# Transformer block: causal attention, then a gated GELU MLP

A Trainium2 kernel in raw Bass, and a series of changes to it. Each change is traced through the code, then its result is given.

The kernel runs two phases, each a loop over `NCH` = 8 chunks of 512 tokens, joined by scratch tensors in DRAM. In `attention_phase` TensorE walks the list `order` and fills three rotating banks `fbank` with projections, weighted values and transposed inputs, while `ubank` takes scores and transposed probabilities. ScalarE drains each bank into a high part and VectorE into the remaining low part, counted by `s_full`, `s_hi` and `s_lo`; an entry's position among the fills, from `place`, sets both its bank and its wait values. VectorE and ScalarE do the masked softmax, and GpSimd splits weights and computes the inverse roots for the normalisation. `mlp_phase` keeps the same pattern with `gbank` and `hbank`, two prologue steps ahead of its loop, and reuses bank 2 of each for the transposes of the next chunk.

## The inputs

The reference program's inputs, by name, type and shape:

~~~text
L0_attn_x: float32 [16, 256, 256]
L0_attn_W_Q: float32 [16, 256, 128]
L0_attn_W_K: float32 [16, 256, 128]
L0_attn_W_V: float32 [16, 256, 128]
L0_attn_W_O: float32 [16, 128, 256]
L0_attn_b_Q: float32 [16, 128]
L0_attn_b_K: float32 [16, 128]
L0_attn_b_V: float32 [16, 128]
L0_attn_b_O: float32 [256]
L0_ffn_gate_W_packed: int32 [2048, 128]
L0_ffn_gate_scales: float32 [2048, 8]
L0_ffn_up_W_packed: int32 [2048, 128]
L0_ffn_up_scales: float32 [2048, 8]
L0_ffn_down_W_packed: int32 [256, 1024]
L0_ffn_down_scales: float32 [256, 64]
~~~

## The kernel

This version passes the check below. Parts that the changes do not touch are left out, as marked.

~~~python
import concourse.bass as bass
from concourse import mybir
from contextlib import ExitStack
F32 = mybir.dt.float32
F32R = mybir.dt.float32r
I32 = mybir.dt.int32
F16 = mybir.dt.float16
ALU = mybir.AluOpType
ACT = mybir.ActivationFunctionType
P = 128
D = 256
KT = D // P
HEADS = 16
E = 128
SEQ = 256
CHUNK = 512
TT = CHUNK // P
TOKENS = 16 * SEQ
NCH = TOKENS // CHUNK
HG = 4
EPS = 1e-5
MASKED = -100000.0 * float(E) ** 0.5
SCALE = float(E) ** -0.5
MLP = 2048
NT = MLP // P
BLK = 32
PIECES = 3 * NT
PPS = PIECES // NCH
GELU_C = 0.7978845608028654
GELU_A = 0.044715
class Tally:
    def __init__(self, sem, value=0):
        self.sem, self.value = sem, value
    def add(self, ins, by=1):
        ins.then_inc(self.sem, by)
        self.value += by
        return self.value
PAIRS = [pair for h in range(0, HEADS, HG) for pair in (
# ... lines 39 to 41 left out
def attention_phase(nc, x_v, w_pairs, bq, bk, bv, bo, words_v, scales_v, x1_v, w4_v):
    with ExitStack() as ctx:
        def sb(name, shape, dt=F32):
            return ctx.enter_context(nc.sbuf_tensor(name, shape, dt))
        def sem(name):
            return ctx.enter_context(nc.semaphore(name))
# ... lines 48 to 51 left out
        RAW = 2
        raw = sb("w_raw", [P, RAW, 2, D])
        bias_q = sb("bias_q", [P, HEADS])
        bias_k = sb("bias_k", [P, HEADS])
        bias_v = sb("bias_v", [P, HEADS])
        bias_o = sb("bias_o", [P, D])
        mask = sb("mask", [P, SEQ])
# ... lines 59 to 62 left out
        xn = sb("xn", [P, TT, D])
        xnT = [sb(f"xnT_{s}", [P, KT, CHUNK], F32R) for s in ("hi", "lo")]
        qT = [[sb(f"qT{i}_{s}", [P, CHUNK], F32R) for s in ("hi", "lo")] for i in range(2)]
        kT = [[sb(f"kT{i}_{s}", [P, CHUNK], F32R) for s in ("hi", "lo")] for i in range(2)]
        v = [sb(f"v_{s}", [P, TT, HG * E], F32R) for s in ("hi", "lo")]
        probs = [sb(f"probs{b}", [P, 384]) for b in range(2)]
        pT = [[sb(f"pT{b}_{s}", [P, 384], F32R) for s in ("hi", "lo")] for b in range(2)]
        zT = [sb(f"zT_{s}", [P, CHUNK], F32R) for s in ("hi", "lo")]
        words = sb("words", [P, P], I32)
        spread = sb("spread", [P, P], I32)
        scale = sb("scale", [P, P])
        w4 = sb("w4", [P, 2, P])
        w4_p = [[sb(f"w4_{i}{s}", [P, 2, P], F32R) for s in ("hi", "lo")] for i in range(2)]
        nmax = [[sb(f"nmax{i}{b}", [P, 2]) for b in range(2)] for i in range(2)]
        sums = [[sb(f"sums{i}{b}", [P, 2]) for b in range(2)] for i in range(2)]
        rsum = [sb(f"rsum{b}", [P, 2]) for b in range(2)]
        stats = sb("stats", [P, TT, 6])
        mv = sb("mv", [P, TT, 2])
        var_eps = sb("var_eps", [P, TT])
        rstd = sb("rstd", [P, TT])
        token = sb("token", [P, 2])
        FB, UB = 3, 3
        fbank = [ctx.enter_context(nc.psum_tensor(f"fbank{i}", [P, 512], F32)) for i in range(FB)]
        ubank = [ctx.enter_context(nc.psum_tensor(f"ubank{i}", [P, 512], F32)) for i in range(UB)]
        obank = [ctx.enter_context(nc.psum_tensor(f"obank{i}", [P, 2, D], F32)) for i in range(2)]
        s_w = [sem(f"w_loaded{i}") for i in range(RAW)]
        s_w_split = sem("w_split")
        s_bias = sem("bias_loaded")
        s_words = sem("words_loaded")
        s_w4 = sem("w4_dequantised")
        s_w4_hi = sem("w4_hi")
        s_w4_lo = sem("w4_lo")
        s_w4_stored = sem("w4_stored")
        s_const = sem("const_ready")
        s_x = sem("x_loaded")
        s_xres = sem("x_res_loaded")
        s_res_used = sem("residual_added")
        s_stored = sem("x1_stored")
        s_var = sem("variance_ready")
        s_rstd = sem("rstd_ready")
        s_pool = sem("pool_chain")
        s_xn = sem("xn_ready")
        s_full = sem("full_ready")
        s_hi = sem("full_hi")
        s_lo = sem("full_lo")
        s_scores = sem("scores_ready")
        s_masked = sem("masked_ready")
        s_exp = sem("exp_ready")
        s_probs = sem("probs_ready")
        s_pT = sem("pT_ready")
        s_pT_hi = sem("pT_hi")
        s_pT_lo = sem("pT_lo")
        s_out = sem("out_ready")
        s_out_used = sem("out_evacuated")
        s_dve_held = sem("dve_held")
        s_pool_held = sem("pool_held")
        s_dve = sem("dve_chain")
        parts_of = {"q": wq_p, "k": wk_p, "v": wv_p, "o": wo_p}
        def split_count(kind, h):
            return 1 + [(kind, h) in pair for pair in PAIRS].index(True)
        W4_SLOTS = [5, 6, 7, 11, 12, 13]
        assert len(W4_SLOTS) == PPS
        FPC = 2 * HEADS + HEADS + (HEADS // HG) * TT + KT
        assert FPC % FB == 0
        UPC = 2 * HEADS
        FULL0 = KT + 2
        def step_plan(j):
            plan = [("q", j + 1), ("k", j + 1)]
            if j == HEADS - 2:
                plan += [("xT", kt) for kt in range(KT)]
            plan += [("pT", j)]
            if j % HG == 0:
                plan += [("v", t) for t in range(TT)]
            if j > 0:
                plan += [("out", j - 1)]
            if j < HEADS - 1:
                return plan + [("scores", j + 1), ("z", j)]
            return plan + [("z", j), ("scores", j + 1), ("out", j)]
        FULLS = ("q", "k", "v", "z", "xT")
        order = [(j, what) for j in range(HEADS) for what in step_plan(j)]
        place = {}
        for j, what in order:
            if what[0] in FULLS:
                group = j // HG if what[0] == "v" else 0
                place[what + (group,)] = len(place)
        assert len(place) == FPC
        def full_index(kind, n, group=0):
            return place[(kind, n, group)]
        block = ctx.enter_context(nc.Block())
        @block.sync
        def _(sp):
            sp.dma_start(x_in[:], x_v[:, 0:TT, :]).then_inc(s_x, 16)
            for n in range(len(PAIRS)):
                if n >= RAW:
                    sp.wait_ge(s_w_split, n - RAW + 1)
                sp.dma_start(raw[:, n % RAW], w_pairs[n]).then_inc(s_w[n % RAW], 16)
                if n == RAW - 1:
                    for dst, src in ((bias_q, bq), (bias_k, bk), (bias_v, bv)):
                        sp.dma_start(dst[:], src[:, :]).then_inc(s_bias, 16)
                    sp.dma_start(bias_o[:], bo.partition_broadcast(P)).then_inc(s_bias, 16)
                    sp.dma_start(x_res[:], x_v[:, 0:TT, :]).then_inc(s_xres, 16)
        @block.scalar
        def _(act):
            def split_hi(dst, bank, bias=None):
                if bias is None:
                    return act.activation(dst, bank, ACT.Copy)
                return act.activation(dst, bank, ACT.Identity, bias=bias)
            def full(n, dst, bank, bias=None):
                act.wait_ge(s_full, n + 1)
                split_hi(dst, bank, bias).then_inc(s_hi, 1)
            def exps(u, i, b):
                act.wait_ge(s_masked, u + 1)
                pr = probs[b]
                act.activation(pr[:, 0:P], pr[:, 0:P], ACT.Exp, bias=nmax[i][b][:, 0:1],
                               scale=-1.0, accum_out=sums[i][b][:, 0:1])
                act.activation(pr[:, P:384], pr[:, P:384], ACT.Exp, bias=nmax[i][b][:, 1:2],
                               scale=-1.0, accum_out=sums[i][b][:, 1:2]).then_inc(s_exp, 1)
            for kt in range(KT):
                full(kt, xnT[0][:, kt, :], fbank[kt % FB][:])
# ... lines 182 to 186 left out
            def finish(c):
                act.wait_ge(s_res_used, c + 1)
                act.dma_start(x1_v[:, bass.ds(c * TT, TT), :], xn[:]).then_inc(s_stored, 16)
            def w4_store(n, k):
                act.wait_ge(s_w4_lo, n + 2)
                for part in range(2):
                    act.dma_start(w4_v[part][:, bass.ds(n, 1)],
                                  w4_p[k % 2][part][:].bitcast(F32).unsqueeze(1)).then_inc(s_w4_stored, 16)
            def w4_hi(n, k):
                act.wait_ge(s_w4, n + 1)
                act.wait_ge(s_w4_stored, n * 32 + 32)
                act.activation(w4_p[k % 2][0][:], w4[:], ACT.Copy).then_inc(s_w4_hi, 1)
            def w4_load(n):
                act.dma_start(words[:], words_v[:, bass.ds(n * P, P)]).then_inc(s_words, 16)
                act.dma_start(scale[:], scales_v[:, bass.ds(n * P, P)].unsqueeze(1).broadcast_to(
                    [P // 16, 16, P])).then_inc(s_words, 16)
            with act.Fori(0, NCH) as c:
                for j, what in order:
                    kind, m = what
                    if kind == "q" and j == 0:
                        act.wait_ge(s_xn, c + 1)
                        act.dma_start(x_in[:],
                                      x_v[:, bass.ds((c + 1) * TT, TT), :]).then_inc(s_x, 16)
                    if kind == "q" and j == 6:
                        finish(c)
# ... lines 212 to 228 left out
                    elif kind == "pT":
                        for b in range(2):
                            u = 2 * m + b
                            act.wait_ge(s_pT, c * UPC + (u + 1))
                            split_hi(pT[b][0][:], ubank[u % UB][:, 0:384]).then_inc(s_pT_hi, 1)
                        for k, at in enumerate(W4_SLOTS):
                            if j == at + 2:
# ... lines 236 to 249 left out
        def _(pe):
            def three(out, a, b, start, stop, skip=False):
                nc.tensor.matmul(out, a[0], b[0], start=start, stop=False, skip_group_check=skip)
                nc.tensor.matmul(out, a[0], b[1], start=False, stop=False, skip_group_check=skip)
                return nc.tensor.matmul(out, a[1], b[0], start=False, stop=stop,
                                        skip_group_check=skip)
            def bank_free(n):
                pe.wait_ge(s_lo, n - FB + 1)
            def project(n, bank, w, h, first):
                bank_free(n)
                for kt in range(KT):
                    last = three(bank, [p[:, h, kt, :] for p in w], [p[:, kt, :] for p in xnT],
                                 kt == 0, kt == KT - 1)
                last.then_inc(s_full, 1)
            def transpose_x(n, kt, bank):
                for t in range(TT):
                    last = nc.tensor.transpose(bank[:, t * P:(t + 1) * P],
                                               xn[:, t, kt * P:(kt + 1) * P], ident[:])
                last.then_inc(s_full, 1)
            def scores(i, b, bank):
                q, k = qT[i], kT[i]
                o = b * SEQ
                three(bank[:, 0:P], [p[:, o:o + P] for p in q], [p[:, o:o + P] for p in k],
                      True, True)
                three(bank[:, P:384], [p[:, o + P:o + SEQ] for p in q],
                      [p[:, o:o + SEQ] for p in k], True, True).then_inc(s_scores, 1)
# ... lines 276 to 292 left out
            with pe.Fori(0, NCH) as c:
                base = c * FPC
                for j, what in order:
# ... lines 296 to 301 left out
                    if kind in ("q", "k"):
                        if kind == "q" and m < HEADS:
                            pe.wait_ge(s_w_split, split_count("k", m))
                        if kind == "q" and m == HEADS:
                            pe.wait_ge(s_lo, base + (FULL0 + full_index("xT", KT - 1) + 1))
                        project(n, bank[:], wq_p if kind == "q" else wk_p, h, False)
                    elif kind == "xT":
# ... lines 309 to 312 left out
                    elif kind == "v":
                        if m == 0:
                            pe.wait_ge(s_w_split, split_count("v", j + HG - 1))
                        bank_free(n)
                        for kt in range(KT):
# ... lines 318 to 322 left out
                    elif kind == "scores":
                        pe.wait_ge(s_lo, base + (FULL0 + full_index("k", m) + 1))
                        for b in range(2):
                            u = 2 * m + b
                            if m == HEADS:
                                pe.wait_ge(s_pT_lo, c * UPC + (UPC - 1 + b))
                            elif u >= UB:
                                pe.wait_ge(s_pT_lo, c * UPC + (u - UB + 1))
                            scores(h % 2, b, ubank[(u % UPC) % UB])
                    elif kind == "pT":
                        for b in range(2):
                            u = 2 * m + b
                            bank = ubank[u % UB]
                            pr = probs[b]
                            pe.wait_ge(s_probs, c * UPC + (u + 1))
                            nc.tensor.transpose(bank[:, 0:P], pr[:, 0:P], ident[:])
                            nc.tensor.transpose(bank[:, P:2 * P], pr[:, P:2 * P], ident[:])
                            nc.tensor.transpose(bank[:, 2 * P:384], pr[:, 2 * P:384],
                                                ident[:]).then_inc(s_pT, 1)
                    elif kind == "z":
                        bank_free(n)
                        if m % HG == 0:
                            pe.wait_ge(s_lo, base + (FULL0 + full_index("v", TT - 1, m // HG) + 1))
                        e0 = (m % HG) * E
                        for b in range(2):
                            pe.wait_ge(s_pT_lo, c * UPC + (2 * m + b + 1))
                            o = b * SEQ
                            three(bank[:, o:o + SEQ], [p[:, 2 * b, e0:e0 + E] for p in v],
# ... lines 351 to 355 left out
                    elif kind == "out":
                        pe.wait_ge(s_lo, base + (FULL0 + full_index("z", m) + 1))
                        if m == 0:
                            pe.wait_ge(s_out_used, c + 1)
# ... lines 360 to 368 left out
        def _(dve):
            chain = Tally(s_dve)
            def after(ins, loop=None):
                chain.add(ins)
                dve.wait_ge(s_dve, chain.value if loop is None else loop + chain.value)
            def full(n, dst, hi, bank, bias=None):
                dve.wait_ge(s_hi, n + 1)
                if bias is None:
                    ins = dve.tensor_tensor(dst, bank, hi.bitcast(F32), ALU.subtract)
                else:
                    ins = dve.scalar_tensor_tensor(dst, bank, bias, hi.bitcast(F32),
                                                   ALU.add, ALU.subtract)
                ins.then_inc(s_lo, 1)
            def mask_scores(u, i, b, bank):
                dve.wait_ge(s_scores, u + 1)
                dve.sem_inc(s_dve_held, 1)
                for lo, hi, part in ((0, P, 0), (P, 384, 1)):
                    last = dve.tensor_tensor_reduce(
                        out=probs[b][:, lo:hi], in0=bank[:, lo:hi],
                        in1=mask[:, SEQ - (hi - lo):SEQ], scale=-SCALE, scalar=3.0e38,
                        op0=ALU.add, op1=ALU.min, accum_out=nmax[i][b][:, part:part + 1])
                last.then_inc(s_masked, 1)
            def normalise(u, i, b, loop):
                dve.wait_ge(s_exp, u + 1)
                after(dve.reciprocal(rsum[b][:], sums[i][b][:]), loop)
                for lo, hi, part in ((0, P, 0), (P, 384, 1)):
                    last = dve.tensor_scalar_mul(probs[b][:, lo:hi], probs[b][:, lo:hi],
                                                 rsum[b][:, part:part + 1])
                last.then_inc(s_probs, 1)
            def stats_of(src, t, loop):
                for i in (t, t + 1):
                    last = dve.bn_stats(stats[:, i, :], src[:, i, :])
                after(last, loop)
            def moments():
                dve.sem_inc(s_dve_held, 1)
                for t in range(TT):
                    last = dve.bn_aggr(mv[:, t, :], stats[:, t, :])
                last.then_inc(s_var, 1)
            def standardise(dst, src, t):
                for i in (t, t + 1):
                    last = dve.tensor_scalar(dst[:, i, :], src[:, i, :], mv[:, i, 0:1],
                                             rstd[:, i:i + 1], ALU.subtract, ALU.mult)
                return last
            def finish_x1(part, c, loop):
                if part in (0, 1):
                    stats_of(xn, 2 * part, loop)
                    if part == 1:
                        moments()
                elif part in (2, 3):
                    dve.wait_ge(s_rstd, c * 2 + 2)
                    after(standardise(xn, xn, 2 * (part - 2)), loop)
                elif part == 4:
                    dve.wait_ge(s_xres, c * 16 + 16)
                    dve.tensor_tensor(xn[:], xn[:], x_res[:], ALU.add).then_inc(s_res_used, 1)
            def norm_next_x(part, c, loop):
                if part in (0, 1):
                    dve.wait_ge(s_x, c * 16 + 32)
                    stats_of(x_in, 2 * part, loop)
                    if part == 1:
                        moments()
                elif part in (2, 3):
                    dve.wait_ge(s_rstd, c * 2 + 3)
                    dve.wait_ge(s_stored, c * 16 + 16)
                    last = standardise(xn, x_in, 2 * (part - 2))
                    if part == 3:
                        last.then_inc(s_xn, 1)
            def dequantise(n, loop):
# ... lines 436 to 447 left out
                for r in range(2):
                    last = dve.scalar_tensor_tensor(w4[:, r, :], pair[:, r, :], 16384.0,
                                                    scale[:], ALU.mult, ALU.mult)
                last.then_inc(s_w4, 1)
            dve.memset(token[:, 0:1], 0.0).then_inc(s_out_used, 1)
            dve.wait_ge(s_x, 16)
            for t in (0, 2):
                stats_of(x_in, t, None)
            moments()
            dve.wait_ge(s_rstd, 1)
            for t in (0, 2):
                last = standardise(xn, x_in, t)
            last.then_inc(s_xn, 1)
            for kt in range(KT):
                full(kt, xnT[1][:, kt, :], xnT[0][:, kt, :], fbank[kt % FB][:])
            dve.wait_ge(s_bias, 64)
            full(KT, qT[0][1][:], qT[0][0][:], fbank[KT % FB][:], bias_q[:, 0:1])
            full(KT + 1, kT[0][1][:], kT[0][0][:], fbank[(KT + 1) % FB][:], bias_k[:, 0:1])
            dve.wait_ge(s_const, 3)
            for b in range(2):
                mask_scores(b, 0, b, ubank[b])
            for b in range(2):
                normalise(b, 0, b, None)
            per_step = 2 * HEADS + 6 + 4 * PPS
            start = chain.value
            with dve.Fori(0, NCH) as c:
                base = c * FPC
                loop = c * per_step
                for j, what in order:
                    kind, m = what
                    h = m % HEADS
                    if kind in FULLS:
                        i = full_index(kind, m, j // HG if kind == "v" else 0)
                        bank = fbank[(FULL0 + i) % FB][:]
                        n = base + (FULL0 + i)
                        if kind == "q":
                            full(n, qT[h % 2][1][:], qT[h % 2][0][:], bank, bias_q[:, h:h + 1])
# ... lines 485 to 488 left out
                        elif kind == "z":
# ... lines 490 to 492 left out
                            elif 8 <= j < 12:
                                norm_next_x(j - 8, c, loop)
                            for k, at in enumerate(W4_SLOTS):
                                if j == at:
                                    dequantise(c * PPS + k, loop)
                        else:
                            full(n, xnT[1][:, m, :], xnT[0][:, m, :], bank)
                    elif kind == "pT":
                        for b in range(2):
                            u = 2 * m + b
                            dve.wait_ge(s_pT_hi, c * UPC + (u + 1))
                            dve.tensor_tensor(pT[b][1][:], ubank[u % UB][:, 0:384],
                                              pT[b][0][:].bitcast(F32),
                                              ALU.subtract).then_inc(s_pT_lo, 1)
                    elif kind == "scores":
                        for b in range(2):
                            u = 2 * m + b
                            mask_scores(c * UPC + u, h % 2, b, ubank[(u % UPC) % UB])
                        for b in range(2):
                            normalise(c * UPC + (2 * m + b), h % 2, b, loop)
                dve.wait_ge(s_out, c + 1)
                for i in range(2):
                    last = dve.tensor_tensor(xn[:, 2 * i:2 * i + 2, :], obank[i][:],
                                             bias_o[:].unsqueeze(1).broadcast_to([P, 2, D]),
                                             ALU.add)
                last.then_inc(s_out_used, 1)
                dve.wait_ge(s_out_used, c + 2)
            assert chain.value - start == per_step, (chain.value, start)
            for part in range(5):
                finish_x1(part, NCH, NCH * per_step - per_step)
        @block.gpsimd
        def _(pool):
# ... lines 525 to 528 left out
            pool.affine_select(out=ident[:], in_=ident[:], compare_op=ALU.not_equal, fill=1.0,
                               base=0, pattern=[[-1, P]], channel_multiplier=1).then_inc(s_const, 1)
            pool.affine_select(out=mask[:, P:SEQ], in_=mask[:, P:SEQ], compare_op=ALU.is_ge,
                               fill=MASKED, base=0, pattern=[[-1, P]],
                               channel_multiplier=1).then_inc(s_const, 1)
            pool.wait_ge(s_const, 3)
            chain = Tally(s_pool, 2)
            def roots(count, loop):
                pool.wait_ge(s_var, count)
                pool.sem_inc(s_pool_held, 1)
                chain.add(pool.tensor_scalar(var_eps[:], mv[:, :, 1], EPS, 1.0, ALU.add, ALU.mult))
                pool.wait_ge(s_pool, chain.value if loop is None else loop + chain.value)
                pool.tensor_tensor(rstd[:], var_eps[:], power[:], ALU.pow).then_inc(s_rstd, 1)
            roots(1, None)
            def w4_lo(n, k):
                pool.wait_ge(s_w4_hi, n + 1)
                pool.tensor_tensor(w4_p[k % 2][1][:], w4[:], w4_p[k % 2][0][:].bitcast(F32),
                                   ALU.subtract).then_inc(s_w4_lo, 1)
            pool.memset(token[:, 0:1], 0.0).then_inc(s_w4_lo, 1)
            pool.memset(token[:, 1:2], 0.0).then_inc(s_w4_stored, 32)
            for n, pair in enumerate(PAIRS):
                pool.wait_ge(s_w[n % RAW], 16 * (n // RAW + 1))
                views = []
                for i, (kind, h) in enumerate(pair):
                    src = raw[:, n % RAW, i, :]
                    if kind != "o":
                        src = src.rearrange("p (k e) -> p k e", k=KT)
                    views.append((src, parts_of[kind][0][:, h], parts_of[kind][1][:, h]))
                for src, hi, lo in views:
                    chain.add(pool.tensor_copy(hi, src))
                pool.wait_ge(s_pool, chain.value)
                for src, hi, lo in views:
                    last = pool.tensor_tensor(lo, src, hi.bitcast(F32), ALU.subtract)
                last.then_inc(s_w_split, 1)
                if n == len(PAIRS) // 4 - 1:
                    roots(2, None)
                elif n == len(PAIRS) // 2 - 1:
                    w4_lo(0, 0)
                elif n == 3 * len(PAIRS) // 4 - 1:
                    w4_lo(1, 1)
                    w4_lo(2, 2)
                    roots(3, None)
            for k in range(3, PPS):
                w4_lo(k, k)
            with pool.Fori(1, NCH) as c:
                roots(c * 2 + 2, (c - 1) * 2)
                for k in range(3):
                    w4_lo(c * PPS + k, k)
                roots(c * 2 + 3, (c - 1) * 2)
                for k in range(3, PPS):
                    w4_lo(c * PPS + k, k)
            roots(NCH * 2 + 2, (NCH - 2) * 2)
def mlp_phase(nc, x1_v, w4_v, out_v):
    with ExitStack() as ctx:
        def sb(name, shape, dt=F32):
            return ctx.enter_context(nc.sbuf_tensor(name, shape, dt))
        def sem(name):
            return ctx.enter_context(nc.semaphore(name))
        w4 = [sb(f"w4all_{s}", [P, PIECES, 2, P], F32R) for s in ("hi", "lo")]
        ident = sb("ident2", [P, P])
        power = sb("power2", [P, TT])
        x_in = sb("x1_in", [P, TT, D])
        x_res = sb("x1_res", [P, TT, D])
        xn = sb("x1n", [P, TT, D])
        y = sb("y", [P, TT, D])
        xnT = [sb(f"x1nT_{s}", [P, KT, CHUNK], F32R) for s in ("hi", "lo")]
        sq = [sb(f"sq{i}", [P, CHUNK]) for i in range(2)]
        th = [sb(f"th{i}", [P, CHUNK]) for i in range(2)]
        act_v = [sb(f"inter{i}", [P, CHUNK]) for i in range(2)]
        iT = [[sb(f"iT{i}_{s}", [P, CHUNK], F32R) for s in ("hi", "lo")] for i in range(4)]
        stats = sb("stats2", [P, TT, 6])
        mv = sb("mv2", [P, TT, 2])
# ... lines 601 to 603 left out
        gbank = [ctx.enter_context(nc.psum_tensor(f"gbank{i}", [P, 512], F32)) for i in range(3)]
        hbank = [ctx.enter_context(nc.psum_tensor(f"hbank{i}", [P, 512], F32)) for i in range(3)]
        obank = [ctx.enter_context(nc.psum_tensor(f"dbank{i}", [P, 2, D], F32)) for i in range(2)]
# ... lines 607 to 622 left out
        s_arg = sem("tanh_argument_ready")
        s_tanh = sem("tanh_ready")
        s_inter = sem("inter_ready")
        s_iT_hi = sem("inter_hi")
        s_iT_lo = sem("inter_lo")
        s_down = sem("down_ready")
        s_down_used = sem("down_evacuated")
        s_y = sem("y_ready")
        s_stored = sem("out_stored")
        def slot(j):
            return (j % NT) % 3
        def plan(j):
            if j == NT - 2:
                return [("xT", 0), ("down", j), ("gu", j + 2)]
            return [("gu", j + 2), ("down", j)]
        order = [(j, what) for j in range(NT) for what in plan(j)]
        block = ctx.enter_context(nc.Block())
        @block.sync
        def _(sp):
            sp.dma_start(x_in[:], x1_v[:, 0:TT, :]).then_inc(s_x, 16)
            for q in range(NT // 2):
                for part in range(2):
                    sp.dma_start(w4[part][:, q * 6:q * 6 + 6].bitcast(F32), w4_v[part][:, q * 6:q * 6 + 6]
                                 ).then_inc(s_w4[q], 16)
            sp.dma_start(x_res[:], x1_v[:, 0:TT, :]).then_inc(s_xres, 16)
            def look_ahead(c):
                sp.wait_ge(s_xn, c + 1)
                if c is NCH - 1:
                    sp.dma_start(x_in[:], x1_v[:, 0:TT, :]).then_inc(s_x, 16)
                else:
                    sp.dma_start(x_in[:], x1_v[:, bass.ds((c + 1) * TT, TT), :]).then_inc(s_x, 16)
            def finish(c):
                sp.wait_ge(s_y, c + 1)
                sp.dma_start(out_v[:, bass.ds((c - 1) * TT, TT), :], y[:]).then_inc(s_stored, 16)
            def residual(c):
                sp.dma_start(x_res[:], x1_v[:, bass.ds(c * TT, TT), :]).then_inc(s_xres, 16)
# ... lines 659 to 671 left out
        def _(act):
            def x_hi(kt, count):
                act.wait_ge(s_xT, count)
                act.activation(xnT[0][:, kt, :], (gbank, hbank)[kt][2][:],
                               ACT.Copy).then_inc(s_xT_hi, 1)
            def square(n, j):
                act.wait_ge(s_gu, n + 1)
                act.activation(sq[j % 2][:], gbank[slot(j)][:], ACT.Square).then_inc(s_sq, 1)
            def tanh(n, j):
                act.wait_ge(s_arg, n + 1)
                act.activation(th[j % 2][:], th[j % 2][:], ACT.Tanh,
                               scale=GELU_C * GELU_A).then_inc(s_tanh, 1)
            def inter_hi(n, j):
                act.wait_ge(s_inter, n + 1)
                act.activation(iT[j % 4][0][:], act_v[j % 2][:], ACT.Copy).then_inc(s_iT_hi, 1)
            for kt in range(KT):
# ... lines 688 to 709 left out
        def _(pe):
            def three(out, a, b, start, stop, skip=False):
                nc.tensor.matmul(out, a[0], b[0], start=start, stop=False, skip_group_check=skip)
                nc.tensor.matmul(out, a[0], b[1], start=False, stop=False, skip_group_check=skip)
                return nc.tensor.matmul(out, a[1], b[0], start=False, stop=stop,
                                        skip_group_check=skip)
            def transpose_x(count):
                pe.wait_ge(s_xn, count)
                for kt in range(KT):
                    bank = (gbank, hbank)[kt][2]
                    for t in range(TT):
                        last = nc.tensor.transpose(bank[:, t * P:(t + 1) * P],
                                                   xn[:, t, kt:D:KT], ident[:])
                    last.then_inc(s_xT, 1)
            def gate_up(j):
                i = j % NT
                if i % 2 == 0:
                    pe.wait_ge(s_w4[i // 2], 32)
                for up, banks in ((0, gbank), (1, hbank)):
                    for kt in range(KT):
                        n = 6 * (i // 2) + 2 * (i % 2) + up
                        last = three(banks[slot(j)][:], [p[:, n, kt, :] for p in w4],
                                     [p[:, kt, :] for p in xnT], kt == 0, kt == KT - 1)
                last.then_inc(s_gu, 1)
            pe.wait_ge(s_const, 2)
            transpose_x(1)
            pe.wait_ge(s_xT_lo, KT)
            gate_up(0)
            gate_up(1)
            with pe.Fori(0, NCH) as c:
                base = c * NT
                for j, (kind, m) in order:
                    if kind == "xT":
                        pe.wait_ge(s_inter, base + (m + NT - 1))
                        transpose_x(c + 2)
                    elif kind == "gu":
                        if m == NT:
                            pe.wait_ge(s_xT_lo, c * KT + 2 * KT)
                            pe.wait_ge(s_inter, base + NT)
                        elif 3 <= m < NT:
                            pe.wait_ge(s_inter, base + (m - 2))
                        gate_up(m)
                    else:
                        pe.wait_ge(s_iT_hi, base + (m + 1))
                        pe.wait_ge(s_iT_lo, base + (m + 1))
                        if m == 0:
                            pe.wait_ge(s_down_used, c + 1)
                        for t in range(TT):
                            out = obank[t // 2][:, t % 2, :].rearrange("p (h e) -> p h e", e=P)
                            n = 6 * (m // 2) + 4
                            last = three(out, [p[:, t * P:(t + 1) * P] for p in iT[m % 4]],
                                         [p[:, n:n + 2, m % 2, :] for p in w4],
                                         m == 0 and t % 2 == 0, m == NT - 1, skip=True)
                        if m == NT - 1:
                            last.then_inc(s_down, 1)
        @block.vector
        def _(dve):
            chain = Tally(s_dve)
            def after(ins, loop=None):
                chain.add(ins)
                dve.wait_ge(s_dve, chain.value if loop is None else loop + chain.value)
            def stats_of(src, t, loop):
                for i in (t, t + 1):
                    last = dve.bn_stats(stats[:, i, :], src[:, i, :])
                after(last, loop)
            def moments():
                dve.sem_inc(s_dve_held, 1)
                for t in range(TT):
                    last = dve.bn_aggr(mv[:, t, :], stats[:, t, :])
                last.then_inc(s_var, 1)
            def standardise(dst, src, t):
                for i in (t, t + 1):
                    last = dve.tensor_scalar(dst[:, i, :], src[:, i, :], mv[:, i, 0:1],
                                             rstd[:, i:i + 1], ALU.subtract, ALU.mult)
                return last
# ... lines 785 to 800 left out
            def norm_next_x(part, c, loop):
                if part in (0, 1):
                    dve.wait_ge(s_x, c * 16 + 32)
                    stats_of(x_in, 2 * part, loop)
                    if part == 1:
                        moments()
                elif part in (2, 3):
                    dve.wait_ge(s_rstd, c * 2 + 3)
                    last = standardise(xn, x_in, 2 * (part - 2))
                    if part == 3:
                        last.then_inc(s_xn, 1)
            def x_lo(kt, count):
                dve.wait_ge(s_xT_hi, count)
                dve.tensor_tensor(xnT[1][:, kt, :], (gbank, hbank)[kt][2][:],
                                  xnT[0][:, kt, :].bitcast(F32), ALU.subtract).then_inc(s_xT_lo, 1)
            def argument(n, j):
                dve.wait_ge(s_sq, n + 1)
                dve.scalar_tensor_tensor(th[j % 2][:], sq[j % 2][:], 1.0 / GELU_A,
                                         gbank[slot(j)][:], ALU.add, ALU.mult).then_inc(s_arg, 1)
            def gated(n, j, loop):
                dve.wait_ge(s_tanh, n + 1)
                after(dve.scalar_tensor_tensor(act_v[j % 2][:], th[j % 2][:], 1.0,
                                               gbank[slot(j)][:], ALU.add, ALU.mult), loop)
                dve.scalar_tensor_tensor(act_v[j % 2][:], act_v[j % 2][:], 0.5,
                                         hbank[slot(j)][:], ALU.mult, ALU.mult).then_inc(s_inter, 1)
            dve.memset(y[:], 0.0).then_inc(s_down_used, 1)
            dve.wait_ge(s_x, 16)
            for t in (0, 2):
                stats_of(x_in, t, None)
            moments()
            dve.wait_ge(s_rstd, 1)
            for t in (0, 2):
                last = standardise(xn, x_in, t)
            last.then_inc(s_xn, 1)
            for kt in range(KT):
                x_lo(kt, kt + 1)
            for j in range(2):
                argument(j, j)
                gated(j, j, None)
            per_step = NT + 6
            start = chain.value
            with dve.Fori(0, NCH) as c:
                base = c * NT
                loop = c * per_step
                for j, (kind, m) in order:
                    if kind == "xT":
                        for kt in range(KT):
                            x_lo(kt, c * KT + (KT + kt + 1))
                    elif kind == "gu":
                        if m >= 2:
                            argument(base + m, m)
                            dve.wait_ge(s_iT_lo, base + (m - 1))
                            gated(base + m, m, loop)
                        if j < 6:
# ... lines 855 to 861 left out
        def _(pool):
# ... lines 863 to 866 left out
            pool.affine_select(out=ident[:], in_=ident[:], compare_op=ALU.not_equal, fill=1.0,
                               base=0, pattern=[[-1, P]], channel_multiplier=1).then_inc(s_const, 1)
            chain = Tally(s_pool, 1)
            def roots(count, loop):
                pool.wait_ge(s_var, count)
                pool.sem_inc(s_pool_held, 1)
                chain.add(pool.tensor_scalar(var_eps[:], mv[:, :, 1], EPS, 1.0, ALU.add, ALU.mult))
                pool.wait_ge(s_pool, chain.value if loop is None else loop + chain.value)
                pool.tensor_tensor(rstd[:], var_eps[:], power[:], ALU.pow).then_inc(s_rstd, 1)
            def inter_lo(n, j):
                pool.wait_ge(s_iT_hi, n + 1)
                pool.tensor_tensor(iT[j % 4][1][:], act_v[j % 2][:], iT[j % 4][0][:].bitcast(F32),
                                   ALU.subtract).then_inc(s_iT_lo, 1)
# ... lines 880 to 891 left out
def block_kernel(nc, x, w_pairs, bq, bk, bv, bo, words, scales, out):
    x_v = x.rearrange("b (t p) d -> p (b t) d", p=P)
    out_v = out.rearrange("b (t p) d -> p (b t) d", p=P)
    x1 = nc.dram_tensor("x1_scratch", (TOKENS + CHUNK, D), F32, kind="Internal").ap()
    x1_v = x1.rearrange("(t p) d -> p t d", p=P)
    w4_v = [nc.dram_tensor(f"w4_{s}_scratch", (P, PIECES, 2, P), F32, kind="Internal").ap()
            for s in ("hi", "lo")]
    attention_phase(nc, x_v, w_pairs, bq, bk, bv, bo, words, scales, x1_v, w4_v)
    mlp_phase(nc, x1_v[:, TT:, :], w4_v, out_v)
def kernel(**inputs):
# ... lines 902 to 913 left out
    def columns(kind):
        gate, up = (given[f"ffn_{m}_{kind}"].reshape(q, P, 2, -1).transpose(3, 0, 2, 1)
                    for m in ("gate", "up"))
        down = given[f"ffn_down_{kind}"].reshape(2, P, q, -1).transpose(3, 2, 0, 1)
        gate_up = _np.stack([gate, up], axis=3).reshape(gate.shape[0], q, 4, P)
        return _np.concatenate([gate_up, down], axis=2).reshape(gate.shape[0], PIECES * P)
# ... lines 920 to 927 left out
    for name, a in laid.items():
        a = _np.ascontiguousarray(a)
        arrays[f"in_{name}"] = a
        aps.append(nc.dram_tensor(f"in_{name}", a.shape, _mybir.dt.from_np(a.dtype),
                                  kind="ExternalInput").ap())
    out = nc.dram_tensor("out_0", (16, SEQ, D), _mybir.dt.float32, kind="ExternalOutput").ap()
# ... lines 934 to 937 left out
~~~

## The check

Each version is built for the chip and then run in the instruction-level simulator with its race detector on. The run must end, and the outputs must be finite and agree with the reference within bounds. A version can fail by a data race (a PSUM bank conflict among them), a semaphore race, a deadlock, NaN or inf, wrong values, a read of memory that it has not written, or a refusal by the build. The simulator fills memory that was never written with NaN and refuses most reads of bytes that still belong to an earlier tile.

## Change 1, to the kernel above

~~~diff
--- before.py
+++ after.py
@@ -127,14 +127,15 @@
         UPC = 2 * HEADS
         FULL0 = KT + 2
         def step_plan(j):
-            plan = [("q", j + 1), ("k", j + 1)]
+            plan = [("q", j + 1), ("k", j + 1), ("pT", j)]
             if j == HEADS - 2:
-                plan += [("xT", kt) for kt in range(KT)]
-            plan += [("pT", j)]
+                plan += [("xT", 0)]
             if j % HG == 0:
                 plan += [("v", t) for t in range(TT)]
             if j > 0:
                 plan += [("out", j - 1)]
+            if j == HEADS - 2:
+                plan += [("xT", 1)]
             if j < HEADS - 1:
                 return plan + [("scores", j + 1), ("z", j)]
             return plan + [("z", j), ("scores", j + 1), ("out", j)]
~~~

In `step_plan`, `("pT", j)` now directly follows the `q` and `k` entries, and in step `HEADS - 2` the two `xT` entries are separated, the second coming after `("out", j - 1)`. Two things are to be checked: whether `xnT` is overwritten only after the last `q`, `k` and `v` matmuls that read it, and whether `full_index` still matches the order in which `fbank` is filled and drained.

`v` entries appear where `j % HG == 0`, the last time at step 12, and `q` and `k` of head 15 open step 14. These are the last readers of the current `xnT`. After them come `pT` 14, `xT` 0, `out` 13, `xT` 1, `scores` 15 and `z` 14. ScalarE's `full` waits for `s_full` at `n + 1`, and the `xT` transposes raise that count behind the projections. The Trainium skill's TensorE page states that matmuls complete in program order, so both writes of `xnT` follow every old read. `q` 16 waits for `s_lo` at base + 4 + 61 + 1 = base + 66, which both drained `xT` entries supply.

`place` numbers only kinds in `FULLS`. Steps 0 to 13 use 14 × 3 + 16 = 58 numbers; then `q`, `k`, `xT` 0, `xT` 1, `z` take 58 to 62, and step 15 ends at 65, giving 66 = `FPC`. Moving `pT` and `out` shifts no number or bank. `pT` 14 needs probabilities from step 13, and `out` 13 needs `s_lo` at base + 62 from `z` 13, so neither waits on `xT`.

Verdict: it passes the check.

Result: the version passed the check.

## Change 2, to the kernel above

~~~diff
--- before.py
+++ after.py
@@ -824,7 +824,6 @@
                 dve.scalar_tensor_tensor(act_v[j % 2][:], act_v[j % 2][:], 0.5,
                                          hbank[slot(j)][:], ALU.mult, ALU.mult).then_inc(s_inter, 1)
             dve.memset(y[:], 0.0).then_inc(s_down_used, 1)
-            dve.wait_ge(s_x, 16)
             for t in (0, 2):
                 stats_of(x_in, t, None)
             moments()
~~~

The change removes the vector engine's `dve.wait_ge(s_x, 16)` ahead of the first `stats_of(x_in, t, None)` calls in `mlp_phase`. Two things are to be checked: whether the first load of `x_in` is ordered before the `bn_stats` reads by some remaining wait, and whether the first `standardise(xn, x_in, t)` is ordered after that load through `s_rstd` or another semaphore.

`sp.dma_start(x_in[:], x1_v[:, 0:TT, :]).then_inc(s_x, 16)` moves 128 rows of 4 KiB. VectorE's queue now begins with `dve.memset(y[:], 0.0)`, which waits on nothing, and goes straight to `dve.bn_stats(stats[:, i, :], src[:, i, :])` on `x_in`. The wait inside `stats_of` is in `after`, behind those reads, and the next wait on `s_x` is in `norm_next_x` inside the loop.

The memset covers 1024 elements per partition, about 1.07 µs at one per cycle and 0.96 GHz. The Trainium skill's DMA page gives a transfer about 2 µs of fixed cost and counts data as landed only at the full 16. The first `bn_stats` therefore reads `x1_in` before the load. That SBUF was released by `attention_phase`, so its bytes still belong to an earlier tensor.

`standardise` waits for `s_rstd` at 1. `roots` raises it after `s_var`, and `moments` raises `s_var` after the same `bn_stats`. This chain starts at the early reads and never passes through the load. A chip would compute its statistics from stale bytes.

Verdict: it reads memory that it has not written, or goes out of bounds.

Result: the version read memory that it had not written, or went out of bounds.

~~~text
RuntimeError: Attempt to read data for sbuf tensor x1_in (id: 72) accessed memory that's potentially conflicting with
  - wo_hi (line 45, 
~~~

## Change 3, on top of change 1

This one passes the check and is taken as given; later changes start from it.

~~~diff
--- before.py
+++ after.py
@@ -75,7 +75,7 @@
         w4_p = [[sb(f"w4_{i}{s}", [P, 2, P], F32R) for s in ("hi", "lo")] for i in range(2)]
         nmax = [[sb(f"nmax{i}{b}", [P, 2]) for b in range(2)] for i in range(2)]
         sums = [[sb(f"sums{i}{b}", [P, 2]) for b in range(2)] for i in range(2)]
-        rsum = [sb(f"rsum{b}", [P, 2]) for b in range(2)]
+        rsum = [[sb(f"rsum{i}{b}", [P, 2]) for b in range(2)] for i in range(2)]
         stats = sb("stats", [P, TT, 6])
         mv = sb("mv", [P, TT, 2])
         var_eps = sb("var_eps", [P, TT])
@@ -108,6 +108,7 @@
         s_scores = sem("scores_ready")
         s_masked = sem("masked_ready")
         s_exp = sem("exp_ready")
+        s_rsum = sem("sums_inverted")
         s_probs = sem("probs_ready")
         s_pT = sem("pT_ready")
         s_pT_hi = sem("pT_hi")
@@ -389,13 +390,9 @@
                         in1=mask[:, SEQ - (hi - lo):SEQ], scale=-SCALE, scalar=3.0e38,
                         op0=ALU.add, op1=ALU.min, accum_out=nmax[i][b][:, part:part + 1])
                 last.then_inc(s_masked, 1)
-            def normalise(u, i, b, loop):
+            def invert_sums(u, i, b):
                 dve.wait_ge(s_exp, u + 1)
-                after(dve.reciprocal(rsum[b][:], sums[i][b][:]), loop)
-                for lo, hi, part in ((0, P, 0), (P, 384, 1)):
-                    last = dve.tensor_scalar_mul(probs[b][:, lo:hi], probs[b][:, lo:hi],
-                                                 rsum[b][:, part:part + 1])
-                last.then_inc(s_probs, 1)
+                dve.reciprocal(rsum[i][b][:], sums[i][b][:]).then_inc(s_rsum, 1)
             def stats_of(src, t, loop):
                 for i in (t, t + 1):
                     last = dve.bn_stats(stats[:, i, :], src[:, i, :])
@@ -468,8 +465,8 @@
             for b in range(2):
                 mask_scores(b, 0, b, ubank[b])
             for b in range(2):
-                normalise(b, 0, b, None)
-            per_step = 2 * HEADS + 6 + 4 * PPS
+                invert_sums(b, 0, b)
+            per_step = 6 + 4 * PPS
             start = chain.value
             with dve.Fori(0, NCH) as c:
                 base = c * FPC
@@ -510,7 +507,7 @@
                             u = 2 * m + b
                             mask_scores(c * UPC + u, h % 2, b, ubank[(u % UPC) % UB])
                         for b in range(2):
-                            normalise(c * UPC + (2 * m + b), h % 2, b, loop)
+                            invert_sums(c * UPC + (2 * m + b), h % 2, b)
                 dve.wait_ge(s_out, c + 1)
                 for i in range(2):
                     last = dve.tensor_tensor(xn[:, 2 * i:2 * i + 2, :], obank[i][:],
@@ -545,8 +542,27 @@
                 pool.wait_ge(s_w4_hi, n + 1)
                 pool.tensor_tensor(w4_p[k % 2][1][:], w4[:], w4_p[k % 2][0][:].bitcast(F32),
                                    ALU.subtract).then_inc(s_w4_lo, 1)
+            def normalise(u, i, b):
+                pool.wait_ge(s_rsum, u + 1)
+                pool.sem_inc(s_pool_held, 1)
+                for lo, hi, part in ((0, P, 0), (P, 384, 1)):
+                    last = pool.tensor_scalar(probs[b][:, lo:hi], probs[b][:, lo:hi],
+                                              rsum[i][b][:, part:part + 1], 1.0,
+                                              ALU.mult, ALU.mult)
+                last.then_inc(s_probs, 1)
+            def slot(c, j, loop):
+                for b in range(2):
+                    normalise(c * UPC + (2 * (j + 1) + b), (j + 1) % 2, b)
+                if j == 1:
+                    roots(c * 2 + 2, loop)
+                if j == 9:
+                    roots(c * 2 + 3, loop)
+                for k, at in enumerate(W4_SLOTS):
+                    if j == at + 1:
+                        w4_lo(c * PPS + k, k)
             pool.memset(token[:, 0:1], 0.0).then_inc(s_w4_lo, 1)
             pool.memset(token[:, 1:2], 0.0).then_inc(s_w4_stored, 32)
+            PPG = len(PAIRS) * HG // HEADS
             for n, pair in enumerate(PAIRS):
                 pool.wait_ge(s_w[n % RAW], 16 * (n // RAW + 1))
                 views = []
@@ -561,23 +577,17 @@
                 for src, hi, lo in views:
                     last = pool.tensor_tensor(lo, src, hi.bitcast(F32), ALU.subtract)
                 last.then_inc(s_w_split, 1)
-                if n == len(PAIRS) // 4 - 1:
-                    roots(2, None)
-                elif n == len(PAIRS) // 2 - 1:
-                    w4_lo(0, 0)
-                elif n == 3 * len(PAIRS) // 4 - 1:
-                    w4_lo(1, 1)
-                    w4_lo(2, 2)
-                    roots(3, None)
-            for k in range(3, PPS):
-                w4_lo(k, k)
+                if n == 0:
+                    for b in range(2):
+                        normalise(b, 0, b)
+                elif n % PPG in (4, 5, 6):
+                    slot(0, n // PPG * HG + n % PPG - 4, None)
+                elif n % PPG == 0:
+                    slot(0, n // PPG * HG - 1, None)
+            slot(0, HEADS - 1, None)
             with pool.Fori(1, NCH) as c:
-                roots(c * 2 + 2, (c - 1) * 2)
-                for k in range(3):
-                    w4_lo(c * PPS + k, k)
-                roots(c * 2 + 3, (c - 1) * 2)
-                for k in range(3, PPS):
-                    w4_lo(c * PPS + k, k)
+                for j in range(HEADS):
+                    slot(c, j, (c - 1) * 2)
             roots(NCH * 2 + 2, (NCH - 2) * 2)
 def mlp_phase(nc, x1_v, w4_v, out_v):
     with ExitStack() as ctx:
@@ -633,8 +643,10 @@
         def slot(j):
             return (j % NT) % 3
         def plan(j):
+            if j == NT - 3:
+                return [("gu", j + 2), ("xT", 0), ("down", j)]
             if j == NT - 2:
-                return [("xT", 0), ("down", j), ("gu", j + 2)]
+                return [("down", j), ("gu", j + 2)]
             return [("gu", j + 2), ("down", j)]
         order = [(j, what) for j in range(NT) for what in plan(j)]
         block = ctx.enter_context(nc.Block())
@@ -741,7 +753,7 @@
                 base = c * NT
                 for j, (kind, m) in order:
                     if kind == "xT":
-                        pe.wait_ge(s_inter, base + (m + NT - 1))
+                        pe.wait_ge(s_inter, base + (NT - 1))
                         transpose_x(c + 2)
                     elif kind == "gu":
                         if m == NT:
~~~

## Change 4, on top of change 3

~~~diff
--- before.py
+++ after.py
@@ -643,10 +643,8 @@
         def slot(j):
             return (j % NT) % 3
         def plan(j):
-            if j == NT - 3:
-                return [("gu", j + 2), ("xT", 0), ("down", j)]
             if j == NT - 2:
-                return [("down", j), ("gu", j + 2)]
+                return [("xT", 0), ("down", j), ("gu", j + 2)]
             return [("gu", j + 2), ("down", j)]
         order = [(j, what) for j in range(NT) for what in plan(j)]
         block = ctx.enter_context(nc.Block())
@@ -753,7 +751,7 @@
                 base = c * NT
                 for j, (kind, m) in order:
                     if kind == "xT":
-                        pe.wait_ge(s_inter, base + (NT - 1))
+                        pe.wait_ge(s_inter, base + (m + NT - 1))
                         transpose_x(c + 2)
                     elif kind == "gu":
                         if m == NT:
~~~

In `mlp_phase`, `("xT", 0)` moves from step `NT - 3` to the head of step `NT - 2`, and its `s_inter` wait is again written with `m`. Two things are to be checked: whether that wait covers the last reads of `gbank[2]` and `hbank[2]` before `transpose_x` overwrites them, and whether `gate_up(NT)` reads `xnT` only after both of its halves are rewritten.

`slot` gives bank 2 to entries 2, 5, 8, 11 and 14, so `gu` 14 is the chunk's last use of `gbank[2]` and `hbank[2]` before the transposes. ScalarE's `square` reads the first, and `argument` waits for it through `s_sq`. `gated`, which waits for `s_tanh` and so follows `s_arg`, then reads both banks, with `after` between its two instructions, and the second raises `s_inter`. Entry 14 brings that count to base + 15. The `xT` tuple carries `m` = 0, so `base + (m + NT - 1)` is base + 15, and every read is complete before `transpose_x` writes.

In the version it starts from, the list ran `gu` 15, `xT`, `down` 13; now `down` 13 comes first, and `mlp_phase` reads line for line as in the kernel printed above. `gu` 15, the last reader of the old `xnT`, still precedes the transposes. `gate_up(NT)` waits for `s_xT_lo` at c * 2 + 4: two from the prologue and two per trip. Each `x_lo` first waits on `s_xT_hi`, so both halves of both `kt` are rewritten. `down` 14 in between reads `iT` and `w4` only.

Verdict: it passes the check.

Result: the version passed the check.
